# A change to a kernel

A Trainium2 kernel in raw Bass. Each change is traced through the code before it is run; then its result is given, and at the end why.

## The inputs

The reference program's inputs, by name, type and shape:

~~~text
L0_attn_x: float32 [2, 4096, 512]
L0_attn_wq: float32 [512, 512]
L0_attn_wk: float32 [512, 512]
L0_attn_wv: float32 [512, 512]
L0_attn_wo: float32 [512, 512]
L0_attn_wg1: float32 [512, 128]
L0_attn_wg2: float32 [128, 512]
L0_attn_norm_w: float32 [512]
L0_ffn_W_r: float32 [512, 512]
L0_ffn_W_k: float32 [512, 512]
L0_ffn_W_v: float32 [512, 512]
L0_ffn_mu_r: float32 [512]
L0_ffn_mu_k: float32 [512]
L0_c: float32 [2, 512]
L0_wmod: float32 [512, 3072]
~~~

## The kernel

This version passes the check below. Parts that the changes do not touch are left out, as marked.

~~~python
import concourse.bass as bass
from concourse import mybir
from contextlib import ExitStack
F32 = mybir.dt.float32
F32R = mybir.dt.float32r
I32 = mybir.dt.int32
ALU = mybir.AluOpType
ACT = mybir.ActivationFunctionType
P = 128
B, T, E = 2, 4096, 512
H = 4
KT = E // P
TB = 256
NC = TB // P
NB = B * T // TB
# ... lines 16 to 25 stand in the diff
XS = 4
def adaln_kernel(nc, x, wq, wk, wv, wo, wg1, wg2, norm_w, W_r, W_k, W_v, mu_r, mu_k, c, wmod, out):
    xf = x.rearrange("b t e -> (b t) e")
    of = out.rearrange("b t e -> (b t) e")
    x2d = nc.dram_tensor("x2_scratch", (B * T, E), F32, kind="Internal").ap()
    base = nc.sbuf_base + (-nc.sbuf_base) % 64
    def at(name, shape, kb, dt=F32):
        return nc.alloc_sbuf_tensor_at(name, shape, dt, offset=base + int(kb * 1024))
    def sem(ctx, name):
        return ctx.enter_context(nc.semaphore(name))
    def wait(eng, s, value):
        if value > 0:
            eng.wait_ge(s, value)
    with ExitStack() as top:
        bank = [top.enter_context(nc.psum_tensor(f"bank{n}", [P, 512], F32)) for n in range(6)]
# ... lines 41 to 43 left out
        masks = at("masks", [P, 5, 16], 0.5, I32)
# ... lines 45 to 52 left out
        xn = at("xn", [P, NC, E], 26)
        ln = {"xs": xs, "xn": xn,
              "st": at("ln_st", [P, NC, 6], 1.3125), "mv": at("ln_mv", [P, NC, 2], 1.375),
              "ve": at("ln_ve", [P, NC], 1.40625), "rs": at("ln_rs", [P, NC], 1.4375),
              "x_in": [sem(top, f"x_in{n}") for n in range(2)]}
        for name in ("stat", "var", "ve_ready", "rstd", "xn_ready"):
            ln[name] = sem(top, f"ln_{name}")
        W = {}
        for name, kt, n, kb in (("q", KT, E, 30), ("k", KT, E, 46), ("v", KT, E, 62), ("o", KT, E, 78),
                                ("g1", KT, P, 94), ("g2", 1, E, 98)):
# ... lines 63 to 71 left out
def ln_stats(dve, ln, n):
    dve.wait_ge(ln["x_in"][n % 2], 16 * (n // 2 + 1))
    for ch in range(NC):
        last = dve.bn_stats(ln["st"][:, ch, :], chunk(ln, n, ch))
    last.then_inc(ln["stat"], 1)
def ln_var(dve, ln, n):
    dve.wait_ge(ln["stat"], n + 1)
    for ch in range(NC):
        last = dve.bn_aggr(ln["mv"][:, ch, :], ln["st"][:, ch, :])
    last.then_inc(ln["var"], 1)
    dve.wait_ge(ln["var"], n + 1)
    dve.tensor_scalar(ln["ve"][:, :], ln["mv"][:, :, 1], EPS, None, ALU.add).then_inc(ln["ve_ready"], 1)
# ... lines 84 to 89 left out
        last = dve.tensor_scalar(ln["xn"][:, ch, :], chunk(ln, n, ch), ln["mv"][:, ch, 0:1], ln["rs"][:, ch:ch + 1],
                                 ALU.subtract, ALU.mult)
# ... lines 92 to 104 left out
def blocks(nc, at, sem, wait, env):
    bank, lbank, ident, mhalf, masks, ident32 = (
        env[n] for n in ("bank", "lbank", "ident", "mhalf", "masks", "ident32"))
    W, gab, scl, sft, xf, x2d, of = (env[n] for n in ("W", "gab", "scl", "sft", "xf", "x2d", "of"))
    ln, xs, xn = (env[n] for n in ("ln", "xs", "xn"))
    mur, muk = (env["vec"][:, (B + n) * KT:(B + n + 1) * KT] for n in (1, 2))
    cT, nw = env["vec"][:, 0:B * KT], env["vec"][:, B * KT:(B + 1) * KT]
    lvl2, wmod, ones = (env[n] for n in ("lvl2", "wmod", "ones"))
    LAST = NB - 1
# ... lines 114 to 121 stand in the diff
        csil = at("csil", [P, B, KT], 1.46875)
        mean_m = at("mean_m", [P, P], 135)
        maskf = at("maskf", [P, 5, 64], 136)
# ... lines 125 to 132 stand in the diff
        w_in, w_hi, w_lo = ({name: sem(ctx, f"w{name}_{what}") for name in w_raw} for what in ("in", "hi_set", "lo_set"))
        mod_cols, mod_set, gates_sb, mag, sgn, floor, gates_set, diag_set, gates_spread, gab_set = (
            sem(ctx, n) for n in ("mod_cols", "mod_set", "gates_sb", "mag", "sgn", "floor", "gates_set", "diag_set", "gates_spread", "gab_set"))
        nwm_set, mean_ready, mean_copied, wo_centred = (
# ... lines 137 to 144 stand in the diff
        V = [at(f"V{n}", [P, NC, E], 142 + 4 * n) for n in range(2)]
# ... lines 146 to 151 stand in the diff
        mvo = at("mvo", [P, NC, 2], 169.0625)
# ... lines 153 to 155 left out
        S = [at(f"S{n}", [P, H, P], 174 + 2 * n) for n in range(NC)]
        ogT = [at(f"ogT_{part}", [P, NC, KT, P], 178 + 4 * i, F32R) for i, part in enumerate(("hi", "lo"))]
        y = at("y", [P, NC, E], 186)
# ... lines 159 to 167 stand in the diff
        r = at("r", [P, NC, E], 150)
        ka = [at(f"ka_{part}", [P, KT, TB], 190 + 4 * i, F32R) for i, part in enumerate(("hi", "lo"))]
        xr = [at(f"xr_{part}", [P, KT, TB], 198 + 4 * i, F32R) for i, part in enumerate(("hi", "lo"))]
        KK, RR, FV, TT = (bank[4], bank[5]), (bank[2], bank[3]), (lbank[1], lbank[0]), (bank[0], bank[1])
        mm = {n: sem(ctx, f"mm_{n}") for n in ("t1", "q", "k", "v", "g1", "gate", "lvl", "kt", "o", "ds", "t2", "wo",
                                               "fk", "fr", "fv")}
        h_full, q_sig, k_f, v_sb, g1_hi, gate_sb, kt_sb, ogt_hi, merged_act, qf_sb = (
            sem(ctx, n) for n in ("h_full", "q_sig", "k_f", "v_sb", "g1_hi", "gate_sb", "kt_sb", "ogt_hi", "merged_act", "qf_sb"))
        h_hi, q_sb, qodd, f_eq, f_sb, level, merged, g1_lo, ogt_lo, s_mid, s_new, og_sb, sto_s, varo, ve_o, y_sb = (
            sem(ctx, n) for n in ("h_hi", "q_sb", "qodd", "f_eq", "f_sb", "level", "merged", "g1_lo", "ogt_lo",
                                  "s_mid", "s_new", "og_sb", "sto_s", "varo", "ve_o", "y_sb"))
        rstdo, h_lo, x2_sb = (sem(ctx, n) for n in ("rstdo", "h_lo", "x2_sb"))
        x_out = [sem(ctx, f"x_out{n}") for n in range(2)]
        raw_in = {name: sem(ctx, f"raw_f{name}_in") for name in "krv"}
        fw_hi = {name: sem(ctx, f"f{name}_hi_set") for name in "krv"}
        fw_lo = {name: sem(ctx, f"f{name}_lo_set") for name in "krv"}
# ... lines 184 to 194 stand in the diff
                def store(n):
                    if n < NB:
                        sp.wait_ge(x2_sb, 2 * (n + 1))
                    else:
                        sp.wait_ge(x3, 2 * (n - NB + 1))
                    dst = x2d if n < NB else of
# ... lines 201 to 217 left out
                sp.wait_ge(mod_cols, 1)
                rows_in(w_raw["v"], env["wv"], w_in["v"])
                rows_in(w_raw["g1"], env["wg1"], w_in["g1"])
                rows_in(w_raw["g2"], env["wg2"], w_in["g2"])
                ln_load(sp, ln, xf, 1)
                rows_in(w_raw["o"], env["wo"], w_in["o"])
# ... lines 224 to 229 stand in the diff
                        sp.wait_ge(w_lo["k"], 2)
                    if n + 2 < 2 * NB:
                        wait(sp, x_out[n % 2], 16 * (n // 2))
                        sp.wait_ge(ln["stat"], n + 1)
                        ln_load(sp, ln, xf if n + 2 < NB else x2d, n + 2)
                    if n == LAST - 1:
                        sp.wait_ge(fw_lo["k"], KT)
                        sp.dma_start(raw["v"][:, :, :], env["W_v"].rearrange("(k p) n -> p k n", p=P)).then_inc(raw_in["v"], 16)
# ... lines 238 to 244 left out
            def _(pool):
# ... lines 246 to 248 left out
                def add(n, ch):
                    pool.wait_ge(y_sb, 2 * n + ch + 1)
                    dst = chunk(ln, n, ch)
# ... lines 252 to 257 left out
                def add3(m, ch):
                    pool.wait_ge(rv, 2 * m + ch + 1)
                    dst = chunk(ln, NB + m, ch)
# ... lines 261 to 316 left out
            def _(act):
# ... lines 318 to 349 left out
                def gate(n, par, ch):
# ... lines 351 to 356 left out
                def spread_diagonal(n):
                    act.wait_ge(merged, NM * (n + 1))
                    wait(act, mm["o"], 2 * n)
                    for b in range(QB):
                        quad = slice(32 * b, 32 * b + 32)
# ... lines 362 to 380 stand in the diff
                def keys_turned(n, ch):
                    act.wait_ge(mm["kt"], kept(n, ch))
                    act.copy(Kt[:, ch, :, :].rearrange("p h t -> p (h t)"), bank[4 + ch][:, :]).then_inc(kt_sb, 1)
                def weight_high(name):
                    act.wait_ge(raw_in[name], 16)
                    act.wait_ge(mm[{"k": "q", "r": "k", "v": "v"}[name]], 2 * NB)
                    act.copy(F[name][0][:, :, :], raw[name][:, :, :]).then_inc(fw_hi[name], 1)
                def high(m, name):
                    ready, used, part, full, done = ((xk_f, "fk", xk, xk32, xk_hi) if name == "k" else
# ... lines 390 to 400 left out
                def square(m, pair):
                    part = rl[:, 2 * pair:2 * pair + 2, :].rearrange("p k t -> p (k t)")
# ... lines 403 to 546 left out
            def _(dve):
# ... lines 548 to 553 left out
                def q_silu(n, par, pair):
                    dve.wait_ge(q_sig, 2 * n + pair + 1)
                    dst = Q[par][:, 4 * pair:4 * pair + 4, :, :]
                    dve.scalar_tensor_tensor(out=dst, in0=bank[2 + pair][:, :].rearrange("p (g b t) -> p g b t", b=QB, t=32),
                                             scalar=QSCALE, in1=dst,
                                             op0=ALU.mult, op1=ALU.mult).then_inc(q_sb, 1)
                def f_signed(n, par, pair, eq):
                    dve.wait_ge(k_f, 2 * n + pair + 1)
                    dst = f[:, 4 * pair:4 * pair + 4, :].rearrange("p g t -> p (g t)")
                    wait(dve, f_sb, 2 * n + pair)
                    dve.tensor_scalar(eq, dst, 0.5, 2.0, ALU.is_equal, ALU.mult).then_inc(f_eq, 1)
                    dve.wait_ge(f_eq, 2 * n + pair + 1)
                    dve.scalar_tensor_tensor(out=dst, in0=eq, scalar=-1.0, in1=dst,
                                             op0=ALU.add, op1=ALU.mult).then_inc(f_sb, 1)
                def q_odd(n, par):
                    dve.wait_ge(f_sb, 2 * (n + 1))
                    dve.wait_ge(q_sb, 2 * (n + 1))
                    dve.tensor_tensor(out=Qo[par], in0=Q[par][:, :, :, 1::2],
                                      in1=f[:, :, :].rearrange("p g (b t) -> p g b t", b=QB)[:, :, :, 1::2],
                                      op=ALU.mult).then_inc(qodd, 1)
# ... lines 574 to 577 left out
                def ogt_low(n, ch):
                    dve.wait_ge(ogt_hi, 2 * n + ch + 1)
                    dve.tensor_tensor(out=ogT[1][:, ch, :, :].rearrange("p k t -> p (k t)"), in0=bank[ch][:, :],
                                      in1=ogT[0][:, ch, :, :].rearrange("p k t -> p (k t)").bitcast(F32),
                                      op=ALU.subtract).then_inc(ogt_lo, 1)
                def wo_scale(n, ch, src):
                    dve.wait_ge(mm["wo"], 2 * n + ch + 1)
                    dve.wait_ge(rstdo, n + 1)
                    if n == 0:
                        dve.wait_ge(gab_set, 2)
                    wait(dve, x2_sb, 2 * (n - 1) + ch + 1)
# ... lines 589 to 645 stand in the diff
                    for ch in range(NC):
# ... lines 647 to 650 left out
                def gated(n, ch):
                    dve.wait_ge(mm["o"], 2 * n + ch + 1)
                    dve.wait_ge(gate_sb, 2 * n + ch + 1)
                    dst = og[n % 2][:, ch, :]
                    dve.tensor_tensor(out=dst, in0=bank[2][:, :], in1=dst, op=ALU.mult).then_inc(og_sb, 1)
                def gated_stats(n, ch):
                    dve.wait_ge(og_sb, 2 * n + ch + 1)
                    dve.bn_stats(sto[:, ch, :], og[n % 2][:, ch, :]).then_inc(sto_s, 1)
# ... lines 659 to 665 stand in the diff
                    dve.wait_ge(s_new, state_news(n - 1))
                    for h in range(H):
                        last = dve.scalar_tensor_tensor(out=S[1][:, h, :], in0=S[0][:, h, :], scalar=tot[:, h, 0:1],
                                                        in1=bank[3][:, h * P:(h + 1) * P], op0=ALU.mult, op1=ALU.add)
                    last.then_inc(s_mid, 1)
# ... lines 671 to 677 stand in the diff
                    last.then_inc(s_new, 1)
                def shift(m, name):
                    if name == "k":
                        dve.wait_ge(h_sb, m + 1)
                        if m == 0:
                            dve.wait_ge(mm["lvl"], NL * LAST)
                            dve.wait_ge(qf_sb, LAST)
                        dve.tensor_tensor(out=dd[:, :, :], in0=h2[:, :, 1:TB + 1], in1=h2[:, :, 0:TB], op=ALU.subtract).then_inc(diff, 1)
# ... lines 686 to 691 left out
                    dst, mu, s = (xk32, muk, xk_f) if name == "k" else (xr32, mur, xr_f)
# ... lines 693 to 702 left out
                def low(m, name):
                    part, full, hi_s, lo_s = (xk, xk32, xk_hi, xk_lo) if name == "k" else (xr, xr32, xr_hi, xr_lo)
# ... lines 705 to 707 left out
                def weight_low(name, quarters):
                    hi, lo = F[name]
                    dve.wait_ge(fw_hi[name], 1)
                    for k in quarters:
                        dve.tensor_tensor(out=lo[:, k, :], in0=raw[name][:, k, :], in1=hi[:, k, :].bitcast(F32),
                                          op=ALU.subtract).then_inc(fw_lo[name], 1)
# ... lines 714 to 724 left out
                def mod_columns(n, dst, src, place, added):
                    dve.wait_ge(mod_cols, n + 1)
                    view = src[:, place * KT * B:(place + 1) * KT * B].rearrange("p (t b) -> p b t", b=B)
                    dve.tensor_scalar(dst[:, :, :], view, added, None, ALU.add).then_inc(mod_set, 1)
                def second_mods():
                    dve.wait_ge(mod_cols, 6)
                    dve.tensor_scalar(scl[1][:, :, :], bank[1][:, 16:24].rearrange("p (t b) -> p b t", b=B), 1.0, None, ALU.add)
                    dve.tensor_copy(sft[1][:, :, :], bank[1][:, 24:32].rearrange("p (t b) -> p b t", b=B))
                    for v in range(2):
                        last = dve.tensor_copy(graw[:, v * B * KT:(v + 1) * B * KT].rearrange("p (b t) -> p b t", b=B),
                                               bank[1][:, 8 * v:8 * v + 8].rearrange("p (t b) -> p b t", b=B))
                    last.then_inc(gates_sb, 1)
                    dve.wait_ge(gates_sb, 1)
                    dve.scalar_tensor_tensor(out=gmag[:, :], in0=graw[:, :], scalar=-1.0, in1=graw[:, :],
                                             op0=ALU.mult, op1=ALU.max).then_inc(mag, 1)
                    dve.tensor_scalar(gsgn[:, :], graw[:, :], 0.0, 2.0, ALU.is_ge, ALU.mult).then_inc(sgn, 1)
                    dve.wait_ge(mag, 1)
                    dve.tensor_scalar(gmag[:, :], gmag[:, :], FLOOR, None, ALU.max).then_inc(floor, 1)
                    dve.wait_ge(sgn, 1)
                    dve.wait_ge(floor, 1)
                    dve.scalar_tensor_tensor(out=gmag[:, :], in0=gsgn[:, :], scalar=-1.0, in1=gmag[:, :],
                                             op0=ALU.add, op1=ALU.mult).then_inc(gates_set, 1)
                def centre_wo():
                    dve.wait_ge(mean_copied, 1)
                    for k in range(KT):
                        last = dve.scalar_tensor_tensor(out=w_raw["o"][:, k, :], in0=w_raw["o"][:, k, :], scalar=nw[:, k:k + 1],
                                                        in1=mean_sb[:, :], op0=ALU.mult, op1=ALU.subtract)
                    last.then_inc(wo_centred, 1)
                def spread_ready(v):
                    dve.wait_ge(gates_set, 1)
                    dve.tensor_tensor(out=diag[v][:, :, :], in0=ident[:, :].unsqueeze(1).to_broadcast([P, B * KT, P]),
                                      in1=gmag[:, v * B * KT:(v + 1) * B * KT].unsqueeze(2).to_broadcast([P, B * KT, P]),
                                      op=ALU.mult).then_inc(diag_set, 1)
                def split_low_o(quarters):
                    dve.wait_ge(w_hi["o"], 1)
                    for k in quarters:
                        dve.tensor_tensor(out=W["o"][1][:, k, :], in0=w_raw["o"][:, k, :], in1=W["o"][0][:, k, :].bitcast(F32),
                                          op=ALU.subtract).then_inc(w_lo["o"], 1)
# ... lines 763 to 795 stand in the diff
                        weight_low("k", [2, 3])
# ... lines 797 to 807 left out
                    gated_stats(n, 0)
# ... lines 809 to 815 stand in the diff
                        wo_scale(n - 1, 1, bank[1])
                    if n == LAST - 1:
                        weight_low("r", [3])
                    gated(n, 1)
                    gated_stats(n, 1)
# ... lines 821 to 848 stand in the diff
                    gated(n, 0)
# ... lines 850 to 928 left out
                dve.wait_ge(mod_cols, 2)
# ... lines 930 to 932 left out
                for b in range(QB):
                    quad = slice(32 * b, 32 * b + 32)
                    dve.tensor_copy(masks[quad, :, :], maskf[quad, :, 16 * b:16 * b + 16])
# ... lines 936 to 941 stand in the diff
                crossing()
                for m in range(1, NB):
                    ffn_body(m)
            @block.tensor
            def _(pe):
# ... lines 947 to 959 left out
                def t1(n):
# ... lines 961 to 987 left out
                def near_scores(n, par):
# ... lines 989 to 992 left out
                    pe.wait_ge(qodd, n + 1)
                    wait(pe, merged_act, 3 * n - 1)
# ... lines 995 to 1019 stand in the diff
                                                 start=True, stop=True)
# ... lines 1021 to 1057 left out
                def attention_body(n):
# ... lines 1059 to 1065 left out
                    if n > 0:
                        pe.wait_ge(h_full, 4 * (n + 2))
                        t2(n - 1, 1 - par, 0)
                        wait(pe, y_sb, 2 * (n - 1))
                        t2(n - 1, 1 - par, 1)
                    pe.wait_ge(h_lo, n + 2)
                    wait(pe, og_sb, 2 * n)
# ... lines 1073 to 1091 stand in the diff
                        mod_product(5, bank[1])
# ... lines 1093 to 1109 stand in the diff
                        pe.wait_ge(s_mid, n)
                        if n == 1:
# ... lines 1112 to 1149 left out
                def crossing():
                    n, par = LAST, LAST % 2
                    near_scores(n, par)
                    pe.wait_ge(h_sb, 1)
# ... lines 1154 to 1179 stand in the diff
                    pe.wait_ge(relu, 1)
                    turn_keys(n, par, 0)
                    pe.wait_ge(merged_act, 3 * (n + 1))
# ... lines 1183 to 1302 left out
~~~

## The check

Each version is built for the chip and then run in the instruction-level simulator with its race detector on. The run must end, and the outputs must be finite and agree with the reference within bounds. A version can fail by a data race, a semaphore race, a deadlock, NaN or inf, wrong values, a read of memory that it has not written, or a refusal by the build. The simulator fills memory that was never written with NaN and refuses most reads of bytes that still belong to an earlier tile. The race detector takes semaphore waits and drains, with what follows from them, as order. Queue order serves between TensorE's matmuls and transposes, except in the row-tile case below; on another engine it does not order a compute instruction's write after an earlier compute instruction's read, whatever the distance. It also counts as data races, when nothing orders them, two engines on one PSUM bank and 32-partition quadrant, reads included; two matmuls from different row tiles of one tiling mode into one bank and quadrant; and two Pool instructions in which different Q7 cores both read or both write the same 16 partitions, the cores being counted from each operand's start partition. A wait on an engine's compute instruction covers its earlier compute instructions. Most reads of SBUF or PSUM bytes last written under another tensor's name are refused, padding included.

## Change 1, to the kernel above

~~~diff
--- before.py
+++ after.py
@@ -16,10 +16,11 @@
 BPB = NB // B
 G = H * NC
 LEVELS = [1, 2, 4, 8, 16, 32, 64]
-NL = len(LEVELS)
-NM = 6
+PAIRS = (2, 8)
+NL = 5
+NU = 5
+NM = 10
 QB = P // 32
-NU = len(LEVELS)
 EPS = 1e-5
 FLOOR = 0.25
 QSCALE = float(2 * P) ** -0.5
@@ -114,8 +115,8 @@
     SA, CA, GA, SB, CB, GB = range(6)
     MODS = (CA, SA, GA, GB, CB, SB)
     with ExitStack() as ctx:
-        mod_raw = {v: at(f"mod_raw{v}", [P, KT, E], kb) for v, kb in ((CA, 120), (SA, 160), (GA, 178), (GB, 186), (CB, 78), (SB, 86))}
-        w_raw = {"q": at("raw_q", [P, KT, E], 170), "k": at("raw_k", [P, KT, E], 18), "v": at("raw_v", [P, KT, E], 120),
+        mod_raw = {v: at(f"mod_raw{v}", [P, KT, E], kb) for v, kb in ((CA, 78), (SA, 86), (GA, 178), (GB, 186), (CB, 78), (SB, 86))}
+        w_raw = {"q": at("raw_q", [P, KT, E], 170), "k": at("raw_k", [P, KT, E], 18), "v": at("raw_v", [P, KT, E], 160),
                  "o": at("raw_o", [P, KT, E], 194), "g1": at("raw_g1", [P, KT, P], 202), "g2": at("raw_g2", [P, 1, E], 204)}
         vrows = at("vrows", [(B + 3) * KT, P], 134)
         csig = at("csig", [P, B * KT], 134.5)
@@ -125,8 +126,8 @@
         mean_sb = at("mean_sb", [P, E], 146)
         nwm = at("nwm", [P, KT, P], 148)
         diag = [at(f"diag{n}", [P, B * KT, P], kb) for n, kb in enumerate((178, 202))]
-        warm = at("warm", [P, 1], 206.5)
-        graw, gmag, gsgn = (at(name, [P, 2 * B * KT], 206 + n / 8) for n, name in enumerate(("graw", "gmag", "gsgn")))
+        warm = at("warm", [P, 1], 207.4375)
+        graw, gmag, gsgn = (at(name, [P, 2 * B * KT], 207.21875 + n / 16) for n, name in enumerate(("graw", "gmag", "gsgn")))
         small_in, vec_turned, vec_sb, sig_ready, silu_ready, const_set, step_pool = (
             sem(ctx, n) for n in ("small_in", "vec_turned", "vec_sb", "sig_ready", "silu_ready", "const_set", "step_pool"))
         mod_in = [sem(ctx, f"mod_in{n}") for n in range(6)]
@@ -137,8 +138,9 @@
             sem(ctx, n) for n in ("nwm_set", "mean_ready", "mean_copied", "wo_centred"))
         hF = at("hF", [P, KT, TB], 102)
         hT = [at(f"hT_{part}", [P, KT, TB], 106 + 4 * i, F32R) for i, part in enumerate(("hi", "lo"))]
-        Qx = [at(f"Q{n}", [P, G, QB, 48], 114 + 6 * n) for n in range(2)]
-        Q, Qo = [t[:, :, :, 0:32] for t in Qx], [t[:, :, :, 32:48] for t in Qx]
+        QX = at("QX", [P, G, QB, 96], 114)
+        Q, Qo = (QX[:, :, :, 0:32], QX[:, :, :, 64:96]), (QX[:, :, :, 32:48], QX[:, :, :, 48:64])
+        X = QX[:, :, :, 32:64]
         Qf = at("Qf", [P, G, P], 126)
         K = [at(f"K{n}", [P, G, P], 130 + 4 * n) for n in range(2)]
         f = at("f", [P, G, P], 138)
@@ -146,6 +148,10 @@
         og = [at(f"og{n}", [P, NC, E], 150 + 4 * n) for n in range(2)]
         g1 = [at(f"g1_{part}", [P, TB], 158 + i, F32R) for i, part in enumerate(("hi", "lo"))]
         Tot = at("Tot", [P, G * P], 160)
+        TS = at("TS", [P, 312], 206)
+        twice = at("twice", [P, 2, 16], 207.5, I32)
+        T = {2: Tot[:, 0:512], 8: TS[:, 0:128], 32: TS[:, 256:288], 64: TS[:, 288:304], 128: TS[:, 304:312]}
+        D = {2: Tot[:, 512:1024], 8: TS[:, 128:256]}
         A = at("A", [P, G, P], 164)
         A32 = at("A32", [P, G, 32], 168)
         sto = at("sto", [P, NC, 6], 169)
@@ -159,9 +165,9 @@
         raw = {name: at(f"raw_f{name}", [P, KT, E], kb) for name, kb in (("k", 190), ("r", 198), ("v", 190))}
         F = {name: [at(f"f{name}_{part}", [P, KT, E], kb + 8 * i, F32R) for i, part in enumerate(("hi", "lo"))]
              for name, kb in (("k", 30), ("r", 46), ("v", 62))}
-        h2 = at("h2", [P, KT, TB + 1], 102)
-        xk = [at(f"xk_{part}", [P, KT, TB], 106.25 + 4 * i, F32R) for i, part in enumerate(("hi", "lo"))]
-        dd = at("dd", [P, KT, TB], 114.25)
+        h2 = at("h2", [P, KT, TB + 1], 94)
+        xk = [at(f"xk_{part}", [P, KT, TB], 106 + 4 * i, F32R) for i, part in enumerate(("hi", "lo"))]
+        dd = at("dd", [P, KT, TB], 98.25)
         xk32 = at("xk32", [P, KT, TB], 130)
         rl = at("rl", [P, KT, TB], 138)
         xr32 = at("xr32", [P, KT, TB], 142)
@@ -184,11 +190,15 @@
         relu, ka_hi, h_sb, r_sig, xk_hi, xr_hi = (sem(ctx, n) for n in ("relu", "ka_hi", "h_sb", "r_sig", "xk_hi_s", "xr_hi_s"))
         halo, diff, xk_f, xr_f, xk_lo, xr_lo, sq, ka_lo, rv = (
             sem(ctx, n) for n in ("halo", "diff", "xk_f", "xr_f", "xk_lo_s", "xr_lo_s", "sq", "ka_lo_s", "rv"))
-        r_gb, x3 = (sem(ctx, n) for n in ("r_gb", "x3"))
+        r_gb, x3, x_set, tabs = (sem(ctx, n) for n in ("r_gb", "x3", "x_set", "tabs"))
         def level_bank(idx, par):
             return lbank[(idx + par) % 2]
         def near(par):
             return level_bank(1, par)[:, 0:G * 48].rearrange("p (g t) -> p g t", g=G)
+        def near_diagonal(par):
+            return near(par)[:, :, 16 * par:16 * par + 32]
+        def near_odd(par):
+            return near(par)[:, :, 32 - 32 * par:48 - 32 * par]
         with nc.Block() as block:
             @block.sync
             def _(sp):
@@ -224,6 +234,7 @@
                 mod_load(GA)
                 mod_load(GB)
                 mod_load(CB)
+                sp.wait_ge(mod_cols, 2)
                 mod_load(SB)
                 for n in range(2 * NB - 1):
                     if n == 0:
@@ -362,19 +373,19 @@
                         last = act.copy(A[quad, :, quad], A32[quad, :, :])
                     last.then_inc(merged_act, 1)
                 def merge_32(n, par):
-                    act.wait_ge(mm["lvl"], NL * n + 6)
-                    src = level_bank(6, par)[:, 0:G * 16].rearrange("p (g t) -> p g t", t=32)
+                    act.wait_ge(mm["lvl"], NL * n + 4)
+                    src = level_bank(4, par)[:, 0:G * 16].rearrange("p (g t) -> p g t", t=32)
                     for q in range(2):
                         for o in range(2):
                             tile = slice(64 * q + 32 * o, 64 * q + 32 * o + 32)
                             last = act.copy(A[64 * q:64 * q + 32, o::2, 64 * q + 32:64 * q + 64], src[tile, :, :])
                     last.then_inc(merged_act, 1)
                 def q_final(n, par):
-                    act.wait_ge(level, NU * n + 6)
+                    act.wait_ge(level, NU * n + 4)
                     act.copy(Qf[:, :, 0:64].rearrange("p g (b t) -> p g b t", b=2), Q[par][:, :, 0:2, :]).then_inc(qf_sb, 1)
                 def merge_64(n, par):
-                    act.wait_ge(mm["lvl"], NL * n + 7)
-                    src = level_bank(7, par)[:, 0:G * 32].rearrange("p (g t) -> p g t", t=32)
+                    act.wait_ge(mm["lvl"], NL * n + 5)
+                    src = level_bank(5, par)[:, 0:G * 32].rearrange("p (g t) -> p g t", t=32)
                     for c in range(2):
                         last = act.copy(A[0:64, :, 64 + 32 * c:96 + 32 * c], src[64 * c:64 * c + 64, :, :])
                     last.then_inc(merged_act, 1)
@@ -589,57 +600,111 @@
                     dve.scalar_tensor_tensor(out=y[:, ch, :], in0=src[:, :], scalar=rso[:, ch:ch + 1],
                                              in1=gab[:, n // BPB, :],
                                              op0=ALU.mult, op1=ALU.mult).then_inc(y_sb, 1)
-                def tots(par, m):
-                    cnt = G * P // m
-                    off = G * P - 2 * cnt
-                    t = f[:, :, :].rearrange("p g t -> p (g t)") if m == 1 else Tot[:, off:off + cnt]
-                    return t.rearrange("p (n two) -> p n two", two=2)
+                def first_update(n, par):
+                    dve.wait_ge(mm["lvl"], NL * n + 1)
+                    dve.wait_ge(merged, NM * n + 1)
+                    dve.wait_ge(qodd, n + 1)
+                    tq, tk = Q[par].rearrange("p g b (n two) -> p g b n two", two=2), K[par][:, :, 0::2]
+                    fe = f[:, :, 0::2]
+                    fq = f[:, :, :].rearrange("p g (b t) -> p g b t", b=QB)[:, :, :, 0::2]
+                    dve.tensor_tensor(out=T[2].rearrange("p (g n) -> p g n", g=G), in0=fe, in1=f[:, :, 1::2], op=ALU.mult
+                                      ).then_inc(tabs, 1)
+                    dve.tensor_tensor(out=tq[:, :, :, :, 1], in0=Qo[par], in1=fq, op=ALU.mult)
+                    dve.tensor_tensor(out=tq[:, :, :, :, 0], in0=tq[:, :, :, :, 0], in1=fq, op=ALU.mult)
+                    dve.tensor_tensor(out=tk, in0=tk, in1=f[:, :, 1::2], op=ALU.mult).then_inc(level, 1)
+                def fours(t):
+                    return t.rearrange("p (n four) -> p n four", four=4)
+                def spread_over(t, m):
+                    return t.rearrange("p (gb n) -> p gb n", gb=G * QB).unsqueeze(3).to_broadcast([P, G * QB, 8 // m, m])
+                def quarters(view, m):
+                    return view.rearrange("p g b (n four m) -> p (g b) n four m", four=4, m=m)
+                def neighbours(n, i):
+                    m = PAIRS[i]
+                    dve.wait_ge(tabs, 8 * n + 4 * i + 1)
+                    t, d = fours(T[m]), fours(D[m])
+                    dve.tensor_tensor(out=d[:, :, 0:3], in0=t[:, :, 0:3], in1=t[:, :, 1:4], op=ALU.mult).then_inc(tabs, 1)
+                def variants(n, par, i):
+                    m = PAIRS[i]
+                    t, d, q, x = fours(T[m]), fours(D[m]), quarters(Q[par], m), quarters(X, m)
+                    dve.wait_ge(level, NU * n + i + 1)
+                    dve.tensor_tensor(out=x[:, :, :, 1, :], in0=q[:, :, :, 3, :], in1=spread_over(t[:, :, 2], m), op=ALU.mult)
+                    dve.tensor_tensor(out=x[:, :, :, 2, :], in0=q[:, :, :, 2, :], in1=spread_over(t[:, :, 1], m), op=ALU.mult)
+                    dve.wait_ge(tabs, 8 * n + 4 * i + 2)
+                    dve.tensor_tensor(out=x[:, :, :, 3, :], in0=q[:, :, :, 3, :], in1=spread_over(d[:, :, 1], m), op=ALU.mult
+                                      ).then_inc(x_set, 1)
+                def joint(n, i):
+                    m = PAIRS[i]
+                    t, d = fours(T[m]), fours(D[m])
+                    dve.wait_ge(x_set, 2 * n + i + 1)
+                    dve.tensor_tensor(out=d[:, :, 3], in0=d[:, :, 0], in1=t[:, :, 2], op=ALU.mult).then_inc(tabs, 1)
+                    dve.tensor_tensor(out=t[:, :, 1], in0=d[:, :, 1], in1=t[:, :, 3], op=ALU.mult).then_inc(tabs, 1)
+                    dve.tensor_tensor(out=T[4 * m], in0=d[:, :, 0], in1=d[:, :, 2], op=ALU.mult).then_inc(tabs, 1)
+                def pair_update(n, par, i):
+                    m = PAIRS[i]
+                    t, d, q, x = fours(T[m]), fours(D[m]), quarters(Q[par], m), quarters(X, m)
+                    kk = K[par][:, :, :].rearrange("p g t -> p (g t)").rearrange("p (n four m) -> p n four m", four=4, m=m)
+                    dve.wait_ge(mm["lvl"], NL * n + 2 + i)
+                    dve.wait_ge(tabs, 8 * n + 4 * i + 5)
+                    dve.tensor_tensor(out=q[:, :, :, 1, :], in0=q[:, :, :, 1, :], in1=spread_over(t[:, :, 0], m), op=ALU.mult)
+                    dve.tensor_tensor(out=q[:, :, :, 2, :], in0=q[:, :, :, 2, :], in1=spread_over(d[:, :, 0], m), op=ALU.mult)
+                    dve.tensor_tensor(out=q[:, :, :, 3, :], in0=q[:, :, :, 3, :], in1=spread_over(d[:, :, 3], m), op=ALU.mult)
+                    nb = G * P // (4 * m)
+                    for j, u in ((0, t[:, :, 1]), (1, d[:, :, 2]), (2, t[:, :, 3])):
+                        last = dve.tensor_tensor(out=kk[:, :, j, :], in0=kk[:, :, j, :], in1=u.unsqueeze(2).to_broadcast([P, nb, m]),
+                                                 op=ALU.mult)
+                    last.then_inc(level, 1)
+                def pair_merge(n, par, i):
+                    m = PAIRS[i]
+                    first = NM * n + 2 + 4 * i
+                    c = 8 // m
+                    src = level_bank(2 + i, par)[:, 0:2 * G * 24].rearrange("p (s gn j m) -> p s gn j m", s=2, j=3, m=m)
+                    sq_, sx = src[:, par], src[:, 1 - par]
+                    dst = A32[:, :, :].rearrange("p g (n four m) -> p (g n) four m", four=4, m=m)
+                    near_m = masks[:, 1 + 2 * i, :].rearrange("p (n two m) -> p n two m", two=2, m=m)
+                    far_m = masks[:, 2 + 2 * i, :].rearrange("p (n two m) -> p n two m", two=2, m=m)
+                    def grouped(v):
+                        return v.unsqueeze(1).to_broadcast([P, G, c, m])
+                    def over(v):
+                        return v.rearrange("p (g n) m -> p g n m", g=G)
+                    dve.wait_ge(mm["lvl"], NL * n + 2 + i)
+                    dve.wait_ge(merged, first)
+                    dve.copy_predicated(over(dst[:, :, 2, :]), grouped(far_m[:, :, 0, :]), over(sq_[:, :, 1, :])).then_inc(merged, 1)
+                    dve.copy_predicated(over(dst[:, :, 3, :]), grouped(far_m[:, :, 1, :]), over(sx[:, :, 0, :])).then_inc(merged, 1)
+                    dve.copy_predicated(over(dst[:, :, 1, :]), grouped(near_m[:, :, 0, :]), over(sq_[:, :, 0, :]))
+                    dve.wait_ge(merged, first + 2)
+                    dve.copy_predicated(A32[:, :, :].rearrange("p g (n x) -> p g n x", n=c)[:, :, :, 2 * m:4 * m],
+                                        twice[:, i, :].rearrange("p (n x) -> p n x", n=c).unsqueeze(1).to_broadcast([P, G, c, 2 * m]),
+                                        src[:, 1 - par, :, 1:3, :].rearrange("p (g n) j m -> p g n (j m)", g=G)).then_inc(merged, 1)
+                    dve.wait_ge(merged, first + 3)
+                    dve.copy_predicated(over(dst[:, :, 3, :]), grouped(near_m[:, :, 1, :]), over(sq_[:, :, 2, :])).then_inc(merged, 1)
                 def level_update(n, par, m, idx):
                     nb = G * P // (2 * m)
-                    t = tots(par, m)
+                    t = T[m].rearrange("p (n two) -> p n two", two=2)
                     dve.wait_ge(mm["lvl"], NL * n + idx)
-                    if idx <= 5:
-                        dve.wait_ge(merged, NM * n + idx)
-                    if m == 1:
-                        dve.wait_ge(qodd, n + 1)
-                        tq, tk = Q[par].rearrange("p g b (n two) -> p g b n two", two=2), K[par][:, :, 0::2]
-                        fe = f[:, :, 0::2]
-                        fq = f[:, :, :].rearrange("p g (b t) -> p g b t", b=QB)[:, :, :, 0::2]
-                        dve.tensor_tensor(out=tq[:, :, :, :, 1], in0=Qo[par], in1=fq, op=ALU.mult)
-                        dve.tensor_tensor(out=tq[:, :, :, :, 0], in0=tq[:, :, :, :, 0], in1=fq, op=ALU.mult)
-                        dve.tensor_tensor(out=tk, in0=tk, in1=f[:, :, 1::2], op=ALU.mult).then_inc(level, 1)
-                        dve.tensor_tensor(out=Tot[:, 0:G * P // 2].rearrange("p (g n) -> p g n", g=G), in0=fe,
-                                          in1=f[:, :, 1::2], op=ALU.mult)
-                        level_merge(n, par, 1, 1)
-                        return
-                    cnt2 = G * P // (2 * m)
-                    off2 = G * P - 2 * cnt2
                     dve.wait_ge(level, NU * n + idx - 1)
-                    dve.tensor_tensor(out=Tot[:, off2:off2 + cnt2], in0=t[:, :, 0], in1=t[:, :, 1], op=ALU.mult)
-                    if m <= 16:
-                        q = Q[par].rearrange("p g b (n two m) -> p (g b) n two m", two=2, m=m)[:, :, :, 1, :]
-                        tq = t[:, :, 0:1].rearrange("p (g n) one -> p g n one", g=G * QB).to_broadcast([P, G * QB, 16 // m, m])
-                    else:
-                        c = m // 32
-                        q = Q[par].rearrange("p g (n two c) t -> p (g n) two c t", two=2, c=c)[:, :, 1, :, :]
-                        tq = t[:, :, 0:1].unsqueeze(2).to_broadcast([P, nb, c, 32])
+                    if m == 32:
+                        dve.wait_ge(tabs, 8 * (n + 1))
+                    dve.tensor_tensor(out=T[2 * m], in0=t[:, :, 0], in1=t[:, :, 1], op=ALU.mult)
+                    c = m // 32
+                    q = Q[par].rearrange("p g (n two c) t -> p g n two c t", two=2, c=c)[:, :, :, 1, :, :]
                     k = K[par][:, :, :].rearrange("p g t -> p (g t)").rearrange("p (n two m) -> p n two m", two=2, m=m)[:, :, 0, :]
                     if m == 64:
                         wait(dve, mm["o"], 2 * n)
-                        dve.tensor_tensor(out=Qf[:, :, 64:128].rearrange("p g (c t) -> p g c t", c=2), in0=q, in1=tq, op=ALU.mult)
+                        dve.tensor_tensor(out=Qf[:, :, 64:128].rearrange("p g (c t) -> p g c t", c=2), in0=q[:, :, 0, :, :],
+                                          in1=t[:, :, 0:1].unsqueeze(2).to_broadcast([P, nb, c, 32]), op=ALU.mult)
                     else:
-                        dve.tensor_tensor(out=q, in0=q, in1=tq, op=ALU.mult)
+                        dve.tensor_tensor(out=q[:, :, :, 0, :], in0=q[:, :, :, 0, :],
+                                          in1=t[:, :, 0].rearrange("p (g n) -> p g n", g=G).unsqueeze(3).to_broadcast([P, G, 2, 32]),
+                                          op=ALU.mult)
                     dve.tensor_tensor(out=k, in0=k, in1=t[:, :, 1:2].to_broadcast([P, nb, m]), op=ALU.mult).then_inc(level, 1)
-                def level_merge(n, par, m, idx):
-                    nb = 16 // m
-                    dst = A32[:, :, :].rearrange("p g (n two m) -> p g n two m", two=2, m=m)[:, :, :, 1, :]
-                    src = near(par)[:, :, 32:48] if m == 1 else level_bank(idx, par)[:, 0:G * 16].rearrange("p (g t) -> p g t", g=G)
-                    msk = masks[:, idx - 1, :].rearrange("p (n m) -> p n m", m=m).unsqueeze(1).to_broadcast([P, G, nb, m])
-                    dve.copy_predicated(dst, msk, src.rearrange("p g (n m) -> p g n m", m=m)).then_inc(merged, 1)
+                def first_merge(n, par):
+                    dve.wait_ge(merged, NM * n + 1)
+                    dst = A32[:, :, :].rearrange("p g (n two) -> p g n two", two=2)[:, :, :, 1]
+                    dve.copy_predicated(dst, masks[:, 0, :].unsqueeze(1).to_broadcast([P, G, 16]), near_odd(par)).then_inc(merged, 1)
                 def diagonal(n, par):
                     dve.wait_ge(mm["lvl"], NL * n + 1)
                     wait(dve, merged_act, 3 * (n - 1) + 1)
-                    dve.tensor_tensor(out=A32[:, :, :], in0=near(par)[:, :, 0:32],
+                    dve.tensor_tensor(out=A32[:, :, :], in0=near_diagonal(par),
                                       in1=ident32[:, :].unsqueeze(1).to_broadcast([P, G, 32]), op=ALU.mult).then_inc(merged, 1)
                 def gated_var(n):
                     dve.wait_ge(sto_s, 2 * (n + 1))
@@ -659,7 +724,7 @@
                 def state_mid(n):
                     dve.wait_ge(mm["ds"], kept(n, 0))
                     dve.wait_ge(level, NU * (n + 1))
-                    tot = Tot[:, G * P - 2 * G:G * P - G].rearrange("p (h c) -> p h c", c=NC)
+                    tot = T[128].rearrange("p (h c) -> p h c", c=NC)
                     if fresh(n):
                         dve.tensor_copy(S[1][:, :, :].rearrange("p h t -> p (h t)"), bank[3][:, :]).then_inc(s_mid, 1)
                         return
@@ -671,7 +736,7 @@
                 def state_end(n):
                     dve.wait_ge(mm["ds"], kept(n, 1))
                     dve.wait_ge(s_mid, n + 1)
-                    tot = Tot[:, G * P - 2 * G:G * P - G].rearrange("p (h c) -> p h c", c=NC)
+                    tot = T[128].rearrange("p (h c) -> p h c", c=NC)
                     for h in range(H):
                         last = dve.scalar_tensor_tensor(out=S[0][:, h, :], in0=S[1][:, h, :], scalar=tot[:, h, 1:2],
                                                         in1=bank[4][:, h * P:(h + 1) * P], op0=ALU.mult, op1=ALU.add)
@@ -763,33 +828,42 @@
                 def attention_body(n):
                     par = n % 2
                     diagonal(n, par)
+                    first_update(n, par)
+                    neighbours(n, 0)
+                    first_merge(n, par)
+                    variants(n, par, 0)
+                    joint(n, 0)
                     if n > 0:
                         gated_var(n - 1)
-                    for idx, m in enumerate(LEVELS, 1):
-                        level_update(n, par, m, idx)
-                        if m == 1 and n > 0:
-                            ogt_low(n - 1, 0)
-                            ogt_low(n - 1, 1)
-                        if m == 1 and n == 0:
-                            centre_wo()
-                        if m == 16 and n == 0:
-                            second_mods()
-                            spread_ready(0)
-                        if 1 < m <= 16:
-                            level_merge(n, par, m, idx)
-                        if m in (2, 4):
-                            q_silu(n + 1, 1 - par, m // 4)
-                        if m in (8, 16):
-                            dve.wait_ge(mm["t1"], 2 * (n + 2))
-                            f_signed(n + 1, 1 - par, m // 16, xn[:, 0, :])
-                        if m == 16:
-                            q_odd(n + 1, 1 - par)
-                        if m == 32:
-                            ln_stats(dve, ln, n + 2)
-                        if m == 64:
-                            ln_var(dve, ln, n + 2)
-                        if n == LAST - 1 and m in (16, 32):
-                            weight_low("k", [m // 32])
+                        ogt_low(n - 1, 0)
+                        ogt_low(n - 1, 1)
+                    else:
+                        centre_wo()
+                    neighbours(n, 1)
+                    pair_update(n, par, 0)
+                    variants(n, par, 1)
+                    pair_merge(n, par, 0)
+                    q_silu(n + 1, 1 - par, 0)
+                    joint(n, 1)
+                    q_silu(n + 1, 1 - par, 1)
+                    pair_update(n, par, 1)
+                    pair_merge(n, par, 1)
+                    if n == 0:
+                        dve.wait_ge(mod_cols, 6)
+                        second_mods()
+                        spread_ready(0)
+                    dve.wait_ge(mm["t1"], 2 * (n + 2))
+                    f_signed(n + 1, 1 - par, 0, xn[:, 0, :])
+                    if n == LAST - 1:
+                        weight_low("k", [0])
+                    level_update(n, par, 32, 4)
+                    f_signed(n + 1, 1 - par, 1, xn[:, 0, :])
+                    if n == LAST - 1:
+                        weight_low("k", [1])
+                    ln_stats(dve, ln, n + 2)
+                    level_update(n, par, 64, 5)
+                    q_odd(n + 1, 1 - par)
+                    ln_var(dve, ln, n + 2)
                     apply_next(n + 2)
                     g1_low(n + 1)
                     if n == LAST - 1:
@@ -809,7 +883,7 @@
                     if n + 2 < NB:
                         h_high(n + 2)
                     if n == LAST - 1:
-                        dve.wait_ge(h_lo, NB)
+                        dve.wait_ge(mm["gate"], 2 * NB)
                         dve.memset(h2[:, :, 0:1], 0.0).then_inc(halo, 1)
                         weight_low("r", [1, 2])
                     if n > 0:
@@ -821,28 +895,31 @@
                 def crossing():
                     n, par = LAST, LAST % 2
                     diagonal(n, par)
+                    first_update(n, par)
+                    neighbours(n, 0)
+                    first_merge(n, par)
+                    variants(n, par, 0)
+                    ogt_low(n - 1, 0)
+                    joint(n, 0)
                     gated_var(n - 1)
-                    level_update(n, par, 1, 1)
-                    ogt_low(n - 1, 0)
+                    neighbours(n, 1)
                     ogt_low(n - 1, 1)
-                    level_update(n, par, 2, 2)
-                    level_merge(n, par, 2, 2)
+                    pair_update(n, par, 0)
+                    variants(n, par, 1)
+                    pair_merge(n, par, 0)
                     shift(0, "k")
-                    level_update(n, par, 4, 3)
-                    level_merge(n, par, 4, 3)
+                    joint(n, 1)
                     low(0, "k")
-                    level_update(n, par, 8, 4)
-                    level_merge(n, par, 8, 4)
+                    pair_update(n, par, 1)
+                    pair_merge(n, par, 1)
+                    wo_scale(n - 1, 0, bank[3])
                     shift(0, "r")
-                    wo_scale(n - 1, 0, bank[3])
-                    level_update(n, par, 16, 5)
-                    level_merge(n, par, 16, 5)
+                    wo_scale(n - 1, 1, bank[1])
                     low(0, "r")
+                    level_update(n, par, 32, 4)
                     weight_low("v", [0])
-                    level_update(n, par, 32, 6)
-                    wo_scale(n - 1, 1, bank[1])
                     ln_stats(dve, ln, n + 2)
-                    level_update(n, par, 64, 7)
+                    level_update(n, par, 64, 5)
                     ln_var(dve, ln, n + 2)
                     weight_low("v", [1, 2, 3])
                     apply_next(n + 2)
@@ -936,6 +1013,10 @@
                     last = dve.tensor_copy(ident32[quad, :], ident[quad, quad])
                 last.then_inc(mod_set, 1)
                 dve.wait_ge(mod_set, 3)
+                for i, m in enumerate(PAIRS):
+                    first_half = masks[:, 1 + 2 * i, :].rearrange("p (n two m) -> p n two m", two=2, m=m)[:, :, 0, :]
+                    for j in range(2):
+                        dve.tensor_copy(twice[:, i, :].rearrange("p (n two m) -> p n two m", two=2, m=m)[:, :, j, :], first_half)
                 h_high(1)
                 for n in range(LAST):
                     attention_body(n)
@@ -995,25 +1076,31 @@
                     for g in range(G):
                         for b in range(QB):
                             quad = slice(32 * b, 32 * b + 32)
-                            last = pe.matmul(near(par)[quad, g, :], K[par][:, g, quad], Qx[par][:, g, b, :], start=True, stop=True)
+                            last = pe.matmul(near(par)[quad, g, :], K[par][:, g, quad], QX[:, g, b, 48 * par:48 * par + 48],
+                                             start=True, stop=True)
+                    last.then_inc(mm["lvl"], 1)
+                def pair_product(n, par, i):
+                    m = PAIRS[i]
+                    pe.wait_ge(x_set, 2 * n + i + 1)
+                    pe.wait_ge(level, NU * n + i + 1)
+                    if i == 0:
+                        wait(pe, merged_act, 3 * n)
+                    else:
+                        pe.wait_ge(merged, NM * n + 2)
+                    dst = level_bank(2 + i, par)[:, 0:2 * G * 24].rearrange("p (s g t) -> p s g t", s=2, g=G)
+                    for g in range(G):
+                        for b in range(QB):
+                            quad = slice(32 * b, 32 * b + 32)
+                            rhs = QX[:, g, b, 32 * par:32 * par + 64].rearrange("p (s four m) -> p s four m", four=4, m=m)[:, :, 1:4, :]
+                            last = pe.matmul(dst[quad, :, g, :], K[par][:, g, quad], rhs, start=True, stop=True)
                     last.then_inc(mm["lvl"], 1)
                 def level_product(n, par, idx):
                     q, k = Q[par], K[par]
-                    m = LEVELS[idx - 1]
                     pe.wait_ge(level, NU * n + idx - 1)
-                    if idx == 2:
-                        wait(pe, merged_act, 3 * n)
-                    else:
-                        pe.wait_ge(merged, NM * n + idx - 1)
+                    pe.wait_ge(merged, NM * n + (6 if idx == 4 else 10))
                     dst = level_bank(idx, par)
                     for g in range(G):
-                        if m <= 16:
-                            for b in range(QB):
-                                quad = slice(32 * b, 32 * b + 32)
-                                rhs = q[:, g, b, :].rearrange("p (n two m) -> p n two m", two=2, m=m)[:, :, 1, :]
-                                last = pe.matmul(dst[quad, g * 16:g * 16 + 16].rearrange("p (n m) -> p n m", m=m), k[:, g, quad], rhs,
-                                                 start=True, stop=True)
-                        elif m == 32:
+                        if idx == 4:
                             for b in (0, 2):
                                 tile = slice(32 * (b + g % 2), 32 * (b + g % 2) + 32)
                                 last = pe.matmul(dst[tile, g // 2 * 32:g // 2 * 32 + 32], k[:, g, 32 * b:32 * b + 32], q[:, g, b + 1, :],
@@ -1073,19 +1160,18 @@
                     rows_of("q", 0, 2, "q")
                     if n == 0:
                         pe.wait_ge(mean_copied, 1)
-                    level_product(n, par, 2)
+                    pair_product(n, par, 0)
                     wait(pe, s_mid, n)
                     rows_of("q", 1, 2, "q")
                     if n == 0:
                         mod_product(3, bank[1])
-                    level_product(n, par, 3)
                     if n > 0:
                         pe.wait_ge(s_new, state_news(n - 1))
                         pe.wait_ge(kt_sb, kept_before(n))
                     rows_of("k", 0, 4, "k")
                     if n == 0:
                         mod_product(4, bank[1])
-                    level_product(n, par, 4)
+                    pair_product(n, par, 1)
                     pe.wait_ge(h_full, 4 * (n + 2))
                     rows_of("k", 1, 4, "k")
                     if n == 0:
@@ -1093,17 +1179,16 @@
                     if n in (1, 2):
                         pe.wait_ge(ogt_lo, 2 * n)
                         spread_gates(1, n - 1, bank[1])
-                    level_product(n, par, 5)
                     pe.wait_ge(gate_sb, 2 * (n + 1))
                     wait(pe, ogt_lo, 2 * n)
                     v_rows(0)
-                    level_product(n, par, 6)
+                    level_product(n, par, 4)
                     if n == 0:
                         pe.wait_ge(diag_set, 1)
                     if n in (1, 2):
                         pe.wait_ge(gab_set, n + 2)
                     v_rows(1)
-                    level_product(n, par, 7)
+                    level_product(n, par, 5)
                     pe.wait_ge(q_sb, 2 * (n + 2))
                     g1_rows()
                     if n > 0:
@@ -1154,26 +1239,24 @@
                     t2(n - 1, 1 - par, 0)
                     pe.wait_ge(y_sb, 2 * (n - 1))
                     t2(n - 1, 1 - par, 1)
-                    level_product(n, par, 2)
+                    pair_product(n, par, 0)
                     pe.wait_ge(s_mid, n)
                     wo_rows(n - 1, 0, bank[3])
-                    level_product(n, par, 3)
                     wo_rows(n - 1, 1, bank[1])
-                    level_product(n, par, 4)
+                    pair_product(n, par, 1)
                     pe.wait_ge(xk_lo, 1)
                     pe.wait_ge(fw_lo["k"], KT)
                     pe.wait_ge(s_new, state_news(n - 1))
                     fk_rows(0, 0)
                     fk_rows(0, 1)
-                    level_product(n, par, 5)
                     pe.wait_ge(kt_sb, kept_before(n))
                     fk_rows(0, 2)
                     fk_rows(0, 3)
-                    level_product(n, par, 6)
+                    level_product(n, par, 4)
                     pe.wait_ge(og_sb, 2 * n)
                     pe.wait_ge(xr_lo, 1)
                     fr_rows(0)
-                    level_product(n, par, 7)
+                    level_product(n, par, 5)
                     pe.wait_ge(y_sb, 2 * n - 1)
                     fr_rows(1)
                     pe.wait_ge(level, NU * (n + 1))
~~~

### Trace

1. Hunks in order.
- Constants: PAIRS=(2,8), NL=NU=5, NM=10.
- Setup buffers: mod_raw CA and SA go to 78 and 86, raw_v to 160, and warm, graw, gmag and gsgn move up.
- Q0, Q1, Qo0, Qo1 and X become slices of QX at 114.
- New: TS at 206, `twice` at 207.5, and tables T and D in Tot and TS.
- h2, xk and dd move; semaphores x_set and tabs appear; near is split into diagonal and odd views.
- sp gains a wait on mod_cols 2 before SB.
- Merges and q_final get new lvl and level indices.
- DVE: first_update, neighbours, variants, joint, pair_update and pair_merge replace four doubling levels; T[128] serves the state updates.
- DVE bodies are reordered, the halo wait becomes mm["gate"], and `twice` is filled at setup.
- PE: pair_product replaces levels 2 to 5.

2. Space. QX holds 8*4*96*4 = 12288 bytes, so 114 to 126, where Qf starts. TS holds 1248 bytes, so 206 to 207.21875, exactly where graw begins. The three g tables of 64 bytes end at 207.40625, warm starts at 207.4375, and `twice` runs from 207.5 to 207.625. Under a limit near 208 less the base this adds only 0.125 KiB beyond warm; the base value is not printed, so the total cannot be formed.

3. Setup loads. CB goes to 78 over CA: `sp.wait_ge(mod_cols, 1)` stands earlier in the queue. SB goes to 86 over SA, and the new wait for 2 covers it, since MODS orders CA then SA. raw_v now spans 160 to 168 and meets A at 164. The code that first clears A is left out, so that pair stays unjudged.

4. Near views. For par 0 the product reads columns 0:48, Q0 then Qo0: diagonal 0:32, odd 32:48. For par 1 it reads 48:96, Qo1 then Q1: diagonal 16:48, odd 0:16. Both agree with the formulas. X sits on Qo0 and Qo1. Does variants write it too soon? Its wait on level NU*n+1 follows first_update, which waited for lvl NL*n+1. q_odd(n+1) runs after level_update 64 waited for lvl NL*n+5, past both pair products.

5. pair_product operands. For par 0 columns 0:64 are Q then X; for par 1 columns 32:96 are X then Q. `[:, :, 1:4, :]` yields 2*24 = 48 columns per group, and 8 groups fill 384 of 512 columns. pair_merge picks `src[:, par]` for Q, which matches. Its element copies are on DVE from PSUM, and only one tensor input is PSUM.

6. level count: first_update 1, pair_update 2 and 3, level_update 4 and 5. This agrees with NU=5. q_final waits for 4 and the state waits for NU*(n+1).

7. merged count: diagonal 1, first_merge 2, pair_merge 3 to 6, then 7 to 10. NM=10 agrees; idx 4 waits for 6 and idx 5 for 10. Inside pair_merge, the overlapping write of columns 2m:4m waits for first+2, and the last waits for first+3.

8. x_set count: one per variants, two per block, and joint waits for 2n+i+1. It agrees. Since x_set's increment lies after neighbours, joint's reads of D are covered.

9. tabs count. Increments: first_update 1; neighbours(0) 1; joint(0) has three `.then_inc(tabs, 1)`; neighbours(1) 1; joint(1) 3. The sum is 9 per block. The waits use a stride of 8: `8 * n + 4 * i + 1`, `+ 2`, `+ 5`, and `8 * (n + 1)`. Is the stride harmless?

10. n=0 by hand. first_update gives 1 and neighbours(0) waits for 1. It gives 2, and variants waits for 2. joint gives 3, 4, 5; neighbours(1) waits for 5, the write of T[8]. It gives 6, and variants(1) waits for 6. joint(1) gives 7, 8, 9; pair_update(1) waits for 9. Level 32 waits for 8 although T[32] is number 9, but its wait on level 3 follows pair_update(1), which waited for 9. Block 0 is ordered.

11. n=1 by hand. The count enters at 9. first_update writes T[2] as number 10, followed by three multiplies, the last raising level to 6. The next DVE instructions are neighbours(1, 0): `dve.wait_ge(tabs, 8 * n + 4 * i + 1)` is a wait for 9, already met by block 0's joint. It then reads `t[:, :, 0:3]` and `t[:, :, 1:4]` of T[2]. No wait on level 6 stands between, and first_update's own waits (lvl, merged, qodd) precede the write. The write of T[2] and this read have no semaphore between them.

12. Does queue order on DVE close it? The Trainium skill says the drain between Vector operations does not make a same-engine read after write safe and asks for a semaphore. It also reports that one intervening Vector operation removed the stale read on silicon, and three stand here. The check, however, takes waits and drains as order and, between compute instructions, gives queue order only to TensorE. The kernel's habit of self-waits (f_eq, var, mag, floor) fits that.

13. Further in block 1. variants(1, 0) waits for tabs 10, which is first_update, while D[2] comes from neighbours as number 11. Its wait on level 6 also counts an increment that precedes number 11. Between them first_merge waits only for merged NM*1+1, the diagonal. So `d[:, :, 1]` is read unordered too. neighbours(1, 1) waits for 13 while T[8] is number 14; gated_var(0) runs between with waits partly left out, so that one is not needed.

14. Middle and last blocks. At n=7 the count enters at 63, and neighbours waits for 57, so the slack grows; pair_update(7, 0) waits for 61, met before the block. Counts always exceed the waits, so no deadlock comes of it. Values computed in program order by the simulator would likely stay right, so the symptom is an ordering report.

15. Late moves. h2 covers 94 to 98.02 over the g1 weights; memset waits for mm["gate"] 2*NB, past all gate products. dd covers 98.25 to 102.25 and laps 256 bytes onto hF at 102; shift waits for h_sb, while the last hF readers are in lines not printed. This ranks below the tabs fault.

16. Weighing. The stride mismatch is certain on every schedule from block 1 onward: T[2] is written and read on DVE with only an already-met wait between. Forecast: the race detector is expected to report a data race on T[2] (in Tot) or D[2] in the second block. The remaining doubt is whether it lets distance on one queue order a read after a write.

Verdict before the run: it fails with a data race (chance of passing: 7 in 100).

### Result

The version failed with a data race.

~~~text
RaceCondition: Single-core race (core 0)
READ(Tot_117) without proper synchronization with prior op WRITE(Tot_117) which is DVE instruction #144, but this READ is only synchronized with DVE instructions through #143.
Prior Instruction I-4205 : DVE TensorTensor wait:S[qodd]>=2 out=[dt.float32@Tot_117_set:[[1024, 128], [1, 512]]] in=[dt.float32@f_110_set:[[1024, 128], [2, 512]], dt.float32@f_110_set+1:[[1024, 128], [2, 512]]] op=AluOpType.mult  update:S[tabs]++1
Current Instruction I-4210 : DVE TensorTensor wait:S[tabs]>=9 out=[dt.float32@Tot_117_set+512:[[1024, 128], [4, 128], [1, 3]]] in=[dt.float32@Tot_117_set:[[1024, 128], [4, 128], [1, 3]], dt.float32@Tot_117_set+1:[[1024, 128], [4, 128], [1, 3]]] op=AluOpType.mult  update:S[tabs]++1
~~~

## Trying a fix

Steps 9 and 11 found it: `tabs` gains 9 per block but waits stride 8. Write #144, I-4205, is block 1's T[2]; I-4210, `neighbours(1, 0)`, waits only for 9, so is synchronized through #143. All four waits need stride 9.

~~~diff
--- before.py
+++ after.py
@@ -621,5 +621,5 @@
                 def neighbours(n, i):
                     m = PAIRS[i]
-                    dve.wait_ge(tabs, 8 * n + 4 * i + 1)
+                    dve.wait_ge(tabs, 9 * n + 4 * i + 1)
                     t, d = fours(T[m]), fours(D[m])
                     dve.tensor_tensor(out=d[:, :, 0:3], in0=t[:, :, 0:3], in1=t[:, :, 1:4], op=ALU.mult).then_inc(tabs, 1)
@@ -630,5 +630,5 @@
                     dve.tensor_tensor(out=x[:, :, :, 1, :], in0=q[:, :, :, 3, :], in1=spread_over(t[:, :, 2], m), op=ALU.mult)
                     dve.tensor_tensor(out=x[:, :, :, 2, :], in0=q[:, :, :, 2, :], in1=spread_over(t[:, :, 1], m), op=ALU.mult)
-                    dve.wait_ge(tabs, 8 * n + 4 * i + 2)
+                    dve.wait_ge(tabs, 9 * n + 4 * i + 2)
                     dve.tensor_tensor(out=x[:, :, :, 3, :], in0=q[:, :, :, 3, :], in1=spread_over(d[:, :, 1], m), op=ALU.mult
                                       ).then_inc(x_set, 1)
@@ -645,5 +645,5 @@
                     kk = K[par][:, :, :].rearrange("p g t -> p (g t)").rearrange("p (n four m) -> p n four m", four=4, m=m)
                     dve.wait_ge(mm["lvl"], NL * n + 2 + i)
-                    dve.wait_ge(tabs, 8 * n + 4 * i + 5)
+                    dve.wait_ge(tabs, 9 * n + 4 * i + 5)
                     dve.tensor_tensor(out=q[:, :, :, 1, :], in0=q[:, :, :, 1, :], in1=spread_over(t[:, :, 0], m), op=ALU.mult)
                     dve.tensor_tensor(out=q[:, :, :, 2, :], in0=q[:, :, :, 2, :], in1=spread_over(d[:, :, 0], m), op=ALU.mult)
@@ -684,5 +684,5 @@
                     dve.wait_ge(level, NU * n + idx - 1)
                     if m == 32:
-                        dve.wait_ge(tabs, 8 * (n + 1))
+                        dve.wait_ge(tabs, 9 * (n + 1))
                     dve.tensor_tensor(out=T[2 * m], in0=t[:, :, 0], in1=t[:, :, 1], op=ALU.mult)
                     c = m // 32
~~~

Block n enters with 9n, so the waits name the writes of T[2], D[2], T[8], D[8] and T[32] in every block. Every awaited increment stands earlier in the DVE queue, so the higher counts bring no deadlock. No byte moves. The remaining risk is a second fault hidden until now, most likely at the crossing, where `h2` and `dd` have moved and some readers are left out. A pass is more likely than not. Chance of passing: 77 in 100.

The patched version passed the check.

The pass confirms that stride 9 orders the accesses for the checker in every block; the patched version was not run on a chip. It cures the fault and gives up no part of the change. "so is synchronized through #143" is wrong: count 9 is block 0's `joint`, and #143 is the diagonal, awaited through `merged`. "All four waits need stride 9" is too wide: `level` already covered T[32]. No run tested a hunk alone.

## Why change 1 failed

The rule is the checker's: a read needs a wait or a drain, or an order that follows from them, that covers the write, and DVE queue order does not count. Before the change, `merged` at NM * n + 2, an increment behind the write of Tot, protected level 2's read.

Chip harm is not settled. The Trainium skill says the drain does not make read after write safe, yet measured that one intervening DVE operation removed the stale read; three stand between here.

The trace in hindsight. The trace's forecast was right, and steps 9 and 11 decided it.

One slip, in step 15: "h2 covers 94 to 98.02 over the g1 weights". The tile is 4112 bytes and ends at 98.016, so it also laps 16 bytes of the g2 weights at 98, and dd, from 98.25, lies over most of the rest of them. Another slip, in step 2: `twice` is 0.125 KiB long, but it ends at 207.625, about 0.18 KiB past the end of warm. Step 1 counts four doubling levels replaced on DVE, but its list includes `first_update`, which replaces level 1 as well, so it is five. In step 14, "Counts always exceed the waits" is too strong: in block 0 `neighbours` waits for 1 when the count is just 1. A wait for at least a count is met by equality, so the absence of a deadlock stands.

The result settles the doubt in steps 12 and 16: three intervening DVE operations do not order the read for the checker. Step 13's read of D[2] was real by the same arithmetic, 10 awaited against number 11; the patched version waits for 11. Steps 3 and 15 left points open on unprinted lines; the patched version's pass clears them for the checker. Step 13's point about T[8] stays open for the failing version, because the patched version also changes that wait, from 13 to 14.

To carry over. When a change adds a semaphore that is counted across loop trips, or alters its increments, sum the increments over one whole trip and compare with the multiplier of n in each wait; then run trip 1, because in trip 0 a multiplier of n drops out.
